# Gated cross-attention and gated feed-forward block over eight batches

A Trainium2 kernel in raw Bass, and a series of changes to it. Each change is traced through the code, then its result is given.

Five instruction streams in one `nc.Block()` process `NB` = 8 batches, and every stream walks `r` from -2 to 9 in 32 steps per iteration, with `r` = 2 to 5 inside `eng.Fori(1, 3)`. `OFF` and `there` skew the stages, so that in iteration `r` the early stages work on batch `r + 2` while the down projection, the final add and the store work on batch `r - 2`. The tensor engine forms projections, scores, weighted sums and the feed-forward in PSUM, the vector and scalar engines evacuate and split the results into high and low fp16 parts, Pool does small elementwise work such as `split_low` and the final add, and the sync engine issues the DMAs. Order between the streams comes from semaphores that count upwards, such as `c_ready` and `c_free` with `C_USES` = 20 uses per batch. The output tile `yt` is written by `down_b` on the vector engine, gets `x2` added by Pool, is stored by the sync engine, and is guarded by `stored`, which starts with an increment of 16 so that batch `b` waits for `16 * (b + 1)`.

## The inputs

The reference program's inputs, by name, type and shape:

~~~text
x: float32 [8, 256, 512]
ctx_2048: float32 [8, 256, 512]
mask_SxS2_bc0: bool [256, 256]
mask_BxS2_bk0: bool [8, 256]
g_xattn: float32 [1]
g_ffn: float32 [1]
L0_xattn_Wq: float32 [512, 512]
L0_xattn_bq: float32 [512]
L0_xattn_Wk: float32 [128, 512]
L0_xattn_bk: float32 [128]
L0_xattn_Wv: float32 [128, 512]
L0_xattn_bv: float32 [128]
L0_xattn_Wo: float32 [512, 512]
L0_xattn_bo: float32 [512]
L0_ffn_gate_w: float32 [512, 1536]
L0_ffn_up_w: float32 [512, 1536]
L0_ffn_down_w: float32 [1536, 512]
L0_ffn_gate_scale: float32 [1536]
L0_ffn_up_scale: float32 [1536]
L0_ffn_down_scale: float32 [512]
~~~

## The kernel

This version passes the check below. Parts that the changes do not touch are left out, as marked.

~~~python
import concourse.bass as bass
from concourse import mybir
from contextlib import ExitStack
NB, L, D = 8, 256, 512
H, G, HD = 32, 8, 16
HPG = H // G
F = 1536
P = 128
TT = L // P
KT = D // P
FT = F // P
PAIRS = H // 2
KV = G * HD
SX = 4.0
SWQK = 16.0
SWVO = 256.0
SQK = SX * SWQK
SSC = SQK * SQK * 4.0
SM = 2048.0
SA = 64.0
SF = 64.0
BIG = 1.0e30
STEPS = 32
PIECES = {
# ... lines 25 to 35 left out
LATE = [("fsplit", 11)]
OFF = {"down_a": -2, "down_b": -2, "kv": 1, "recip": -1, "stats1": 2, "shift1": 2, "norm1": 2, "spread": -1,
       "split_att": -1, "xT": 2, "out": -1, "q": 2, "stats2": -1, "shift2": -1, "norm2": -1, "x2T": -1, "cT": 2,
       "gu": -1, "fsplit": -1}
A_USES = 7
C_USES = 20
SETUP_USES = 12
def past(eng, sem, count):
    if not isinstance(count, int) or count > 0:
        eng.wait_ge(sem, count)
def place(j):
    at = L * (2 * (j % 2) + j // 2)
    return slice(at, at + L)
def there(r, off):
    return not isinstance(r, int) or 0 <= r + off < NB
def xattn_ffn(nc, x, ctx, mask_qk, mask_pad, g_att, g_ffn, Wq, bq, Wk, bk, Wv, bv, Wo, bo,
              gate_w, up_w, down_w, gate_s, up_s, down_s, ident_in, spread_in, out):
    f32, f16, f8, u8 = mybir.dt.float32, mybir.dt.float16, mybir.dt.float8e4, mybir.dt.uint8
    ALU, ACT, AX = mybir.AluOpType, mybir.ActivationFunctionType, mybir.AxisListType
    es = ExitStack()
    with es:
        def sb(name, shape, dt):
            return es.enter_context(nc.sbuf_tensor(name, shape, dt))
        def sem(name):
            return es.enter_context(nc.semaphore(name))
# ... lines 61 to 71 left out
        mhalf = sb("mhalf", [P, 2], f32)
        mask_u8 = sb("mask_u8", [P, TT, L], u8)
        mask_q, mask_k = sb("mask_q", [P, TT, L], f32), sb("mask_k", [P, TT, L], f32)
        padr_u8 = sb("padr_u8", [P, NB, L], u8)
        padc_u8, padc_all = sb("padc_u8", [NB * TT, P], u8), sb("padc_all", [P, NB * TT], f32)
        row_bq = NB * TT
        row_bk, row_gs = row_bq + KT, row_bq + KT + 1
        row_us = row_gs + FT
# ... lines 80 to 98 left out
        at_h, at_l = sb("at_h", [P, KT, L], f16), sb("at_l", [P, KT, L], f16)
        xb, x2, x2n = sb("xb", [P, TT, D], f32), sb("x2", [P, TT, D], f32), sb("x2n", [P, TT, D], f32)
        h2_h, h2_l = sb("h2_h", [P, KT, L], f16), sb("h2_l", [P, KT, L], f16)
        th, ga = sb("th", [P, 2, L], f32), sb("ga", [P, L], f32)
        ff = sb("ff", [P, 4, L], f32)
        f_h, f_l = sb("f_h", [P, FT, L], f16), sb("f_l", [P, FT, L], f16)
        yt = sb("yt", [P, TT, D], f32)
        bst = [sb(f"bst{i}", [P, TT, 6], f32) for i in range(2)]
        mv = [sb(f"mv{i}", [P, TT, 2], f32) for i in range(2)]
        ve = [sb(f"ve{i}", [P, TT], f32) for i in range(2)]
        rs = [sb(f"rs{i}", [P, TT], f32) for i in range(2)]
        nb_ = [sb(f"nb{i}", [P, TT], f32) for i in range(2)]
        st_q = un[:, :, :].rearrange("p (t a) l -> p t (a l)", t=KT)
        st_k = att_u[:, 0:2, :].rearrange("p a l -> p (a l)")
        st_v = att_u[:, 2:4, :].rearrange("p a l -> p (a l)")
        mask_f = att[:, 0:TT, :]
        st_f = [f[:, :, :].rearrange("p c l -> p (c l)").bitcast(f32) for f in (f_h, f_l)]
        sc = [es.enter_context(nc.psum_tensor(f"sc{i}", [P, 2 * D], f32)) for i in range(2)]
        av = es.enter_context(nc.psum_tensor("av", [P, D], f32))
        pa = es.enter_context(nc.psum_tensor("pa", [P, D], f32))
        pc = [es.enter_context(nc.psum_tensor(f"pc{i}", [P, D], f32)) for i in range(2)]
        q_dram = nc.dram_tensor("q_scratch", [2, D, L], f16, kind="Internal").ap()
        k_dram = nc.dram_tensor("k_scratch", [2, KV, L], f16, kind="Internal").ap()
        ld_ident, ld_wq, ld_wk, ld_wv, ld_wo = sem("ld_ident"), sem("ld_wq"), sem("ld_wk"), sem("ld_wv"), sem("ld_wo")
        ld_mask, ld_small, ld_rows = sem("ld_mask"), sem("ld_small"), sem("ld_rows")
        ld_f = [sem("ld_f0"), sem("ld_f1")]
        f8_done = sem("f8_done")
        ld_x, ld_c, ld_xb = sem("ld_x"), sem("ld_c"), sem("ld_xb")
        set_ready, set_high, set_free = sem("set_ready"), sem("set_high"), sem("set_free")
        sm_rows, masks_f, consts_dve, consts_pool, tanh_g = sem("sm_rows"), sem("masks_f"), sem("consts_dve"), sem("consts_pool"), sem("tanh_g")
        a_ready, a_high, a_free = sem("a_ready"), sem("a_high"), sem("a_free")
        c_ready, c_free = sem("c_ready"), sem("c_free")
        stats = [sem("stats1"), sem("stats2")]
        bnagg = [sem("bnagg1"), sem("bnagg2")]
        vareps = [sem("vareps1"), sem("vareps2")]
        rstd = [sem("rstd1"), sem("rstd2")]
        shift = [sem("shift1"), sem("shift2")]
        normed = [sem("normed1"), sem("normed2")]
        q_out, qs_in, k_out, ks_in = sem("q_out"), sem("qs_in"), sem("k_out"), sem("ks_in")
        mq_ready, mq_sum, padc_ready = sem("mq_ready"), sem("mq_sum"), sem("padc_ready")
        m_ready, m_free, t_ready, t_free = sem("m_ready"), sem("m_free"), sem("t_ready"), sem("t_free")
        exp_done, av_ready, un_ready = sem("exp_done"), sem("av_ready"), sem("un_ready")
        mr_ready, mr_high, mr_free, mr_in = sem("mr_ready"), sem("mr_high"), sem("mr_free"), sem("mr_in")
        den_in, att_in = sem("den_in"), [sem("att_in0"), sem("att_in1")]
        recip_done, rd_high, rd_ready = sem("recip_done"), sem("rd_high"), sem("rd_ready")
        at_high, at_ready = sem("at_high"), sem("at_ready")
        xb_ready = sem("xb_ready")
        x2_high = sem("x2_high")
        tanh_done, ga_done, ff_high, fl_ready = sem("tanh_done"), sem("ga_done"), sem("ff_high"), sem("fl_ready")
        y_ready, stored = sem("y_ready"), [sem("stored0"), sem("stored1")]
        sp_passed, pool_passed, dve_passed, pe_passed = (sem(n) for n in ("sp_passed", "pool_passed", "dve_passed",
                                                                          "pe_passed"))
        mask_qk, mask_pad = mask_qk.bitcast(u8), mask_pad.bitcast(u8)
        x_v = x.rearrange("b (t p) f -> b p t f", p=P)
        c_v = ctx.rearrange("b (t p) f -> b p t f", p=P)
        o_v = out.rearrange("b (t p) f -> b t p f", p=P)
        slabs = ([(gate_w[k * P:(k + 1) * P, :], wg8[:, k, :]) for k in range(KT)]
                 + [(up_w[k * P:(k + 1) * P, :], wu8[:, k, :]) for k in range(KT)]
                 + [(down_w[3 * k * P:3 * (k + 1) * P, :].rearrange("(c p) n -> p c n", p=P),
                     wd8[:, 3 * k:3 * k + 3, :]) for k in range(KT)])
        def iterations(eng, steps):
            for r in (-2, -1, 0, 1):
                steps(r, r % 2)
            with eng.Fori(1, 3) as j:
                for odd in (0, 1):
                    steps(2 * j + odd, odd)
            for r in (6, 7, 8, 9):
                steps(r, r % 2)
        def pieces(r, step):
            for name, n in PIECES[step]:
                if name == "mrow":
                    off = 0 if n == 1 else 1
                else:
                    off = OFF[name]
                if there(r, off):
                    yield name, n, r + off
        def m_unit(r, step):
            u, k = step // 4, step % 4
            if k > 1:
                return None
            off, g = (0, 5 + u) if u < 3 else (1, u - 3)
            return (off, g, k) if there(r, off) else None
        block = es.enter_context(nc.Block())
        @block.sync
        def _(sp):
            def passed(s, n):
                past(sp, s, n)
                if not isinstance(n, int):
                    sp.sem_inc(sp_passed, 1)
            sp.dma_start(xin[:, :, :], x_v[0]).then_inc(ld_x, 16)
            sp.dma_start(ident[:, :], ident_in).then_inc(ld_ident, 16)
            sp.dma_start(st_q[:, :, :], Wq.rearrange("(t p) i -> p t i", p=P)).then_inc(ld_wq, 16)
            sp.dma_start(cin[:, :, :], c_v[0]).then_inc(ld_c, 16)
            sp.dma_start(st_k[:, :], Wk).then_inc(ld_wk, 16)
            sp.dma_start(st_v[:, :], Wv).then_inc(ld_wv, 16)
            sp.dma_start(mask_u8[:, :, :], mask_qk.rearrange("(t p) k -> p t k", p=P)).then_inc(ld_mask, 16)
            sp.dma_start(padc_u8[:, :], mask_pad.rearrange("b (t p) -> (b t) p", p=P)).then_inc(ld_mask, 16)
            sp.dma_start(rows_in[row_bq:row_bk, :], bq.rearrange("(t p) -> t p", p=P)).then_inc(ld_mask, 16)
            sp.dma_start(rows_in[row_bk:row_gs, :], bk.rearrange("(t p) -> t p", p=P)).then_inc(ld_mask, 16)
            sp.dma_start(rows_in[row_gs:row_us, :], gate_s.rearrange("(t p) -> t p", p=P)).then_inc(ld_mask, 16)
            sp.dma_start(rows_in[row_us:row_us + FT, :], up_s.rearrange("(t p) -> t p", p=P)).then_inc(ld_mask, 16)
            sp.dma_start(bv_b[:, :], bv.partition_broadcast(P)).then_inc(ld_small, 16)
            sp.dma_start(tg[:, 0:1], g_att.partition_broadcast(P)).then_inc(ld_small, 16)
            sp.dma_start(tg[:, 1:2], g_ffn.partition_broadcast(P)).then_inc(ld_small, 16)
            sp.dma_start(spread[:, :, :], spread_in).then_inc(ld_small, 16)
            sp.dma_start(tgbo[:, :], bo.partition_broadcast(P)).then_inc(ld_small, 16)
            sp.dma_start(dsb[:, :], down_s.partition_broadcast(P)).then_inc(ld_small, 16)
            sp.dma_start(padr_u8[:, :, :], mask_pad.partition_broadcast(P)).then_inc(ld_rows, 16)
            for s in range(2):
                sp.dma_start(st_f[s][:, :], slabs[s][0]).then_inc(ld_f[s], 16)
            sp.wait_ge(set_ready, 4)
            sp.dma_start(st_q[:, :, :], Wo.rearrange("(t p) i -> p t i", p=P)).then_inc(ld_wo, 16)
            for t in range(TT):
                sp.sem_inc(stored[t], 16)
            def slab(s):
                sp.wait_ge(f8_done, s - 1)
                dst = st_f[s % 2][:, :]
                if s >= 2 * KT:
                    dst = dst.rearrange("p (c n) -> p c n", c=3)
                sp.dma_start(dst, slabs[s][0]).then_inc(ld_f[s % 2], 16)
            def steps(r, par):
                for step in range(STEPS):
                    if step == 0 and there(r, 2) and not (isinstance(r, int) and r == -2):
                        passed(normed[0], 2 * (r + 2))
                        sp.dma_start(xin[:, :, :], x_v[r + 2]).then_inc(ld_x, 16)
                    if step == 0 and there(r, -1):
                        passed(un_ready, 8 * r)
                        passed(recip_done, r - 1)
                        for j in range(HPG):
                            sp.dma_start(den[G * j:G * j + G, :],
                                         un[32 * j + HD:32 * j + HD + 1, :, :]).then_inc(den_in, 16)
                        gather(r - 1, 1)
                    if step == 1 and there(r, 1):
                        b = r + 1
                        passed(q_out, 32 * (b + 1))
                        passed(t_ready, 16 * r)
                        for hf in range(2):
                            for s in range(3):
                                src = q_dram[(0, 1, 0)[s]].rearrange("(p f d) n -> f d p n", f=2, d=HD)[hf]
                                sp.dma_start(qs[1 - par][64 * hf + HD * s:64 * hf + HD * (s + 1), :, :],
                                             src).then_inc(qs_in, 16)
                    if step == 2 and there(r, 2) and not (isinstance(r, int) and r == -2):
                        passed(a_ready, 7 * (r + 1) + 6)
                        sp.dma_start(cin[:, :, :], c_v[r + 2]).then_inc(ld_c, 16)
                    if step == 3 and there(r, 1):
                        b = r + 1
                        passed(a_free, 7 * b + 7)
                        passed(ks_in, 96 * b)
                        sp.dma_start(k_dram[0], kh[:, :]).then_inc(k_out, 16)
                        sp.dma_start(k_dram[1], kl[:, :]).then_inc(k_out, 16)
                        passed(k_out, 32 * (b + 1))
                        if isinstance(b, int) and b < 2:
                            sp.wait_ge(sm_rows, 1)
                        for hf in range(2):
                            for s in range(3):
                                src = k_dram[(0, 0, 1)[s]].rearrange("(g d) n -> d g n", d=HD)
                                sp.dma_start(ks[1 - par][64 * hf + HD * s:64 * hf + HD * (s + 1), :, :],
                                             src).then_inc(ks_in, 16)
                    if step in (4, 8) and there(r, -2):
                        t = step // 4 - 1
                        passed(y_ready, 2 * (r - 2) + t + 1)
                        sp.dma_start(o_v[r - 2][t], yt[:, t, :]).then_inc(stored[t], 16)
                    if step in (14, 30) and there(r, 0 if step == 14 else 1):
                        half, b = (1, r) if step == 14 else (0, r + 1)
                        p_ = par if step == 14 else 1 - par
                        passed(mr_free, 2 * b + half + 1)
                        for v, rows in ((0, nm_h), (1, nm_l)):
                            for hf in range(2):
                                row = 64 * hf + 3 * HD + v
                                sp.dma_start(qs[p_][row:row + 1, 8 * half:8 * half + 8, :],
                                             rows[8 * hf:8 * hf + 8, :]).then_inc(mr_in, 16)
                    if step == 16 and there(r, 2):
                        b = r + 2
                        passed(a_free, 7 * b + 4)
                        passed(qs_in, 96 * b)
                        sp.dma_start(q_dram[0].rearrange("(t p) n -> p t n", p=P), qh[:, :, :]).then_inc(q_out, 16)
                        sp.dma_start(q_dram[1].rearrange("(t p) n -> p t n", p=P), ql[:, :, :]).then_inc(q_out, 16)
                    if step == 16 and there(r, 0):
                        passed(c_free, C_USES * (r - 1) + 4)
                        sp.dma_start(xb[:, :, :], x_v[r]).then_inc(ld_xb, 16)
                    if step == 17 and there(r, 0):
                        passed(un_ready, 8 * r + 4)
                        gather(r, 0)
                    if isinstance(r, int) and (r == -1 or r == 0 and step < 16) and step % 4 == 3:
                        slab(2 + (step // 4 if r == -1 else 8 + step // 4)) if (r == 0 or step // 4 < 8) and \
                            2 + (step // 4 if r == -1 else 8 + step // 4) < len(slabs) else None
                if isinstance(r, int) and r == 9:
                    for t in range(TT):
                        sp.wait_ge(stored[t], 16 * (NB + 1))
            def gather(b, half):
                passed(c_free, C_USES * (b - 1) + 2)
                for gp in range(2):
                    for j in range(HPG):
                        at = 64 * gp + HD * j
                        sp.dma_start(att_u[at:at + HD, 2 * half:2 * half + 2, :],
                                     un[32 * j:32 * j + HD, 4 * half + gp:4 * half + 4:2, :]).then_inc(att_in[half], 16)
            iterations(sp, steps)
        @block.gpsimd
        def _(pool):
            def passed(s, n):
                past(pool, s, n)
                if not isinstance(n, int):
                    pool.sem_inc(pool_passed, 1)
            pool.memset(mhalf[:, :], -0.5)
            for i in range(2):
                last = pool.memset(va[i][:, :, :, HD:32], 1.0)
            last.then_inc(consts_pool, 1)
            pool.wait_ge(consts_pool, 1)
            def power(which, count):
                passed(vareps[which], count)
                pool.tensor_tensor(rs[which][:, :], ve[which][:, :], mhalf[:, :], ALU.pow).then_inc(rstd[which], 1)
            def pad_row(b, p_):
                if isinstance(b, int) and b == 0:
                    pool.wait_ge(ld_rows, 16)
                    pool.wait_ge(masks_f, 4)
                passed(m_ready, 16 * (b - 1))
                pool.tensor_copy(padrow[:, :], padr_u8[:, b, :]).then_inc(mq_sum, 1)
                passed(mq_sum, 2 * b + 1)
                pool.tensor_scalar(padrow[:, :], padrow[:, :], -BIG, None, ALU.mult).then_inc(mq_sum, 1)
                passed(mq_sum, 2 * b + 2)
                passed(m_free, 16 * (b - 1))
                for t in range(TT):
                    pool.tensor_tensor(mq[p_][:, t, :], mask_q[:, t, :], padrow[:, :], ALU.add).then_inc(mq_ready, 1)
            def steps(r, par):
                for step in range(STEPS):
                    if step == 0 and there(r, -2):
                        split_low(r - 2, 11)
                    if step == 2 and there(r, 1):
                        passed(mq_ready, 2 * (r + 1)) if not isinstance(r, int) or r >= 0 else None
                        pad_row(r + 1, 1 - par)
                    if step in (3, 7) and there(r, -2):
                        t = step // 4
                        passed(c_free, C_USES * (r - 2) + 19 + t)
                        pool.tensor_tensor(yt[:, t, :], yt[:, t, :], x2[:, t, :], ALU.add).then_inc(y_ready, 1)
                    if step == 5 and there(r, 2):
                        power(0, r + 3)
                    if step == 12 and there(r, 0):
                        pass
# ... lines 337 to 355 left out
            def split_low(b, c):
                passed(ff_high, FT * b + c + 1)
                if c == 0:
                    passed(c_ready, C_USES * b)
                pool.tensor_tensor(f_l[:, c, :], ff[:, c % 4, :], f_h[:, c, :], ALU.subtract).then_inc(fl_ready, 1)
# ... lines 361 to 363 left out
            def high(dst, src, scale, s, n):
                act.wait_ge(set_ready, n)
                act.activation(dst, src, ACT.Copy, scale=scale).then_inc(s, 1)
            act.wait_ge(ld_small, 96)
            act.activation(tg[:, :], tg[:, :], ACT.Tanh).then_inc(tanh_g, 1)
            def set_up(lo, hi):
                for n in range(lo, hi):
                    bank = sc[n % 4 // 2][:, D * (n % 2):D * (n % 2) + D]
                    if n < 4:
                        high(wq_h[:, n, :], bank, SWQK, set_high, n + 1)
                    elif n == 4:
                        high(wk_h[:, :, :], bank, SWQK, set_high, n + 1)
                    elif n == 5:
                        high(wv_h[:, :, :], bank, SWVO, set_high, n + 1)
                    elif n >= 8:
                        high(wo_h[:, n - 8, :], bank, SWVO, set_high, n + 1)
            def to_f8(s):
                act.wait_ge(ld_f[s % 2], 16 * (s // 2 + 1))
                src = st_f[s % 2][:, :]
                if s >= 2 * KT:
                    src = src.rearrange("p (c n) -> p c n", c=3)
                act.activation(slabs[s][1], src, ACT.Copy, saturate=False).then_inc(f8_done, 1)
# ... lines 386 to 454 left out
            def split_high(b, c):
                act.wait_ge(c_free, C_USES * b + c + 7)
                if c == 0:
                    past(act, c_ready, C_USES * b)
                act.activation(f_h[:, c, :], ff[:, c % 4, :], ACT.Copy).then_inc(ff_high, 1)
            def sums(b, g):
                act.wait_ge(av_ready, 8 * b + g + 1)
                past(act, att_in[g // 4], 128 * b)
                past(act, den_in, 64 * b)
                act.activation(un[:, g, :], av[:, 0:L], ACT.Copy).then_inc(un_ready, 1)
            iterations(act, steps)
        @block.vector
        def _(dve):
            def passed(s, n):
                past(dve, s, n)
                if not isinstance(n, int):
                    dve.sem_inc(dve_passed, 1)
            for i in range(2):
                for hf in range(2):
# ... lines 474 to 476 left out
            dve.tensor_copy(mask_f[:, :, :], mask_u8[:, :, :]).then_inc(masks_f, 1)
            dve.tensor_copy(rows_in[0:NB * TT, :], padc_u8[:, :]).then_inc(masks_f, 1)
            dve.wait_ge(masks_f, 1)
            dve.tensor_scalar(mask_q[:, :, :], mask_f[:, :, :], -BIG, None, ALU.mult).then_inc(masks_f, 2)
# ... lines 481 to 510 left out
            def tile_stats(which, b, t, src):
                dve.bn_stats(bst[which][:, t, :], src[:, t, :]).then_inc(stats[which], 1)
            def piece(name, n, b, par):
# ... lines 514 to 552 left out
                            op0=ALU.mult, op1=ALU.add)
                    last.then_inc(a_free, 1)
                if name == "mrow":
                    dve.wait_ge(mr_high, 2 * b + n + 1)
                    dve.scalar_tensor_tensor(out=nm_l[:, :], in0=av[0:H // 2, 0:L], scalar=-1.0 / SM, in1=nm_h[:, :],
                                             op0=ALU.mult, op1=ALU.subtract).then_inc(mr_free, 1)
                if name == "recip":
                    dve.wait_ge(den_in, 64 * (b + 1))
                    dve.reciprocal(rden[:, :], den[:, :]).then_inc(recip_done, 1)
                    dve.wait_ge(recip_done, b + 1)
                    past(dve, c_ready, C_USES * (b - 1) + 2)
                    dve.tensor_scalar(rd[0:H, :], rden[:, :], SA, None, ALU.mult).then_inc(rd_high, 1)
                    dve.wait_ge(rd_high, b + 1)
                    dve.scalar_tensor_tensor(out=rd[H:2 * H, :], in0=rden[:, :], scalar=SA, in1=rd[0:H, :], op0=ALU.mult,
                                             op1=ALU.subtract).then_inc(rd_ready, 1)
                if name == "spread":
                    dve.wait_ge(c_ready, C_USES * b + n + 1)
                    dve.wait_ge(att_in[n], 128 * (b + 1))
                    dve.tensor_tensor(att[:, 2 * n:2 * n + 2, :], pc[n][:, :].rearrange("p (k l) -> p k l", k=2),
                                      att_u[:, 2 * n:2 * n + 2, :], ALU.mult).then_inc(c_free, 1)
                if name == "split_att":
                    dve.wait_ge(at_high, 2 * b + n + 1)
                    dve.tensor_tensor(at_l[:, 2 * n:2 * n + 2, :], att[:, 2 * n:2 * n + 2, :], at_h[:, 2 * n:2 * n + 2, :],
                                      ALU.subtract).then_inc(at_ready, 1)
                if name == "out":
                    dve.wait_ge(c_ready, C_USES * b + n + 3)
                    dve.wait_ge(xb_ready, b + 1)
                    past(dve, y_ready, 2 * b)
                    dve.scalar_tensor_tensor(out=x2[:, n, :], in0=pc[n][:, :], scalar=tgo[:, :], in1=xb[:, n, :],
                                             op0=ALU.mult, op1=ALU.add).then_inc(c_free, 1)
                    dve.wait_ge(c_free, C_USES * b + n + 3)
                    tile_stats(1, b, n, x2)
                    if n == 1:
                        variance(1, b)
                if name == "x2T":
                    dve.wait_ge(x2_high, 2 * b + n + 1)
                    dve.tensor_tensor(h2_l[:, 2 * n:2 * n + 2, :], pc[n][:, :].rearrange("p (k l) -> p k l", k=2),
                                      h2_h[:, 2 * n:2 * n + 2, :], ALU.subtract).then_inc(c_free, 1)
                if name == "gu":
                    past(dve, c_free, C_USES * b + n + 6)
                    dve.wait_ge(tanh_done, FT * b + n + 1)
                    dve.scalar_tensor_tensor(out=ga[:, :], in0=th[:, n % 2, :], scalar=1.0, in1=pc[n % 2][:, 0:L],
                                             op0=ALU.add, op1=ALU.mult).then_inc(ga_done, 1)
                    dve.wait_ge(ga_done, FT * b + n + 1)
                    past(dve, fl_ready, FT * b + n - 3)
                    dve.scalar_tensor_tensor(out=ff[:, n % 4, :], in0=pc[n % 2][:, L:2 * L], scalar=fuse_s[:, n:n + 1],
                                             in1=ga[:, :], op0=ALU.mult, op1=ALU.mult).then_inc(c_free, 1)
                if name == "down_b":
                    dve.wait_ge(c_ready, C_USES * b + n + 19)
                    dve.wait_ge(stored[n], 16 * (b + 1))
                    dve.tensor_tensor(yt[:, n, :], pc[n][:, :], dsb[:, :], ALU.mult).then_inc(c_free, 1)
            def variance(which, b):
                passed(stats[which], 2 * (b + 1))
                for t in range(TT):
                    last = dve.bn_aggr(mv[which][:, t, :], bst[which][:, t, :])
                last.then_inc(bnagg[which], 1)
                dve.wait_ge(bnagg[which], b + 1)
                dve.tensor_scalar(ve[which][:, :], mv[which][:, :, 1], 1e-5, 1.0 / (SX * SX), ALU.add,
                                  ALU.mult).then_inc(vareps[which], 1)
            def steps(r, par):
                if isinstance(r, int) and r == -2:
                    dve.wait_ge(ld_x, 16)
                    piece("stats1", 0, 0, 0)
                    dve.wait_ge(rstd[0], 1)
                    piece("shift1", 0, 0, 0)
                    set_up()
                for step in range(STEPS):
                    u, k = step // 4, step % 4
                    unit = m_unit(r, step)
                    if unit is not None:
                        off, g, t = unit
                        b, p_ = r + off, (par if off == 0 else 1 - par)
                        past(dve, mq_ready, 2 * (b + 1))
                        past(dve, m_free, 16 * b + 2 * g + t - 1)
                        passed(m_ready, 16 * b + 2 * g + t + 1)
                        for j in range(HPG):
                            pair, hf = 2 * g + j // 2, j % 2
                            col = 16 * (g // 4) + 8 * hf + pair % 8
                            last = dve.tensor_tensor_reduce(junk[:, HPG * t + j, :], sc[k][:, place(j)], mq[p_][:, t, :], 1.0,
                                                            -3.4e38, ALU.add, ALU.max, mx[:, t, col:col + 1])
                        last.then_inc(m_free, 1)
                    if k > 1 and there(r, 0):
                        kt = k - 2
                        past(dve, padc_ready, r + 1)
                        dve.wait_ge(t_ready, 16 * r + 2 * u + kt + 1)
                        past(dve, av_ready, 8 * r + u - 1)
                        dve.scalar_tensor_tensor(
                            out=ws[:, 2 * (u % 2) + kt, :, :], in0=sc[kt][:, :].rearrange("p (j l) -> p j l", j=HPG),
                            scalar=padc[par][:, kt:kt + 1], in1=mask_k[:, kt:kt + 1, :].broadcast_to([P, HPG, L]),
                            op0=ALU.add, op1=ALU.add).then_inc(t_free, 1)
                    before = r if step else r - 1
                    for name, n, b in pieces(before, (step - 1) % STEPS):
                        if isinstance(r, int) and r == -2 and name in ("stats1", "shift1"):
                            continue
                        piece(name, n, b, 1 - par if name == "kv" else par)
            iterations(dve, steps)
        @block.tensor
        def _(pe):
            mm = pe.matmul
            THREE = lambda wh, wl, dh, dl: ((wh, dh), (wh, dl), (wl, dh))
# ... lines 653 to 680 left out
            def a_bank(b, use):
                past(pe, a_free, A_USES * b + use)
            def c_bank(b, use):
                past(pe, c_free, C_USES * b + use - 1)
                return pc[use % 2]
# ... lines 686 to 698 left out
            def scores(b, g, kt, p_):
                if g in (0, 4) and kt == 0:
                    pe.wait_ge(mr_in, 64 * (2 * b + g // 4 + 1))
                past(pe, t_free, 16 * b + 2 * g + kt - 1)
                done = 16 * b + 2 * (g + 5) + kt + 1
                past(pe, m_free, min(done, 16 * NB) if isinstance(done, int) else done)
                for j in range(HPG):
                    pair, at = 2 * g + j // 2, 64 * (j % 2)
                    last = mm(sc[kt][:, place(j)], ks[p_][at:at + 3 * HD + 2, g, kt * P:(kt + 1) * P],
                              qs[p_][at:at + 3 * HD + 2, pair, :], start=True, stop=True)
                last.then_inc(t_ready, 1)
            def weighted(b, g, p_):
                pe.wait_ge(exp_done, 16 * b + 2 * g + 2)
                past(pe, un_ready, 8 * b + g)
                rows = 2 * b + (1 if g < 3 else 2 if g < 7 else 3)
                past(pe, mr_free, min(rows, 2 * NB) if isinstance(rows, int) else rows)
                for kt in range(TT):
                    for j in range(HPG):
                        last = mm(av[32 * j:32 * (j + 1), 0:L], va[p_][:, kt, g, :],
                                  ws[:, 2 * (g % 2) + kt, 2 * (j % 2) + j // 2, :],
                                  start=kt == 0, stop=kt == TT - 1)
                last.then_inc(av_ready, 1)
            def piece(name, n, b):
# ... lines 722 to 790 left out
                if name == "gu":
# ... lines 792 to 796 left out
                    if not isinstance(b, int):
                        pe.sem_inc(pe_passed, 1)
                    for i, w in enumerate((wg8, wu8)):
                        for k in range(KT):
# ... lines 801 to 804 left out
                if name in ("down_a", "down_b"):
                    half = name == "down_b"
                    if not half:
                        c_bank(b, 18 + n)
                    if n == 0:
                        pe.wait_ge(fl_ready, FT * b + (FT if half else FT // 2))
                    if not isinstance(b, int):
                        pe.sem_inc(pe_passed, 1)
                    for c in range(FT // 2 * half, FT // 2 * (half + 1)):
                        for s, d in enumerate((f_h, f_l)):
                            last = mm(pc[n][:, :], d[:, c, n * P:(n + 1) * P], wd8[:, c, :], start=c == 0 and s == 0,
                                      stop=c == FT - 1 and s == 1)
                    if half:
                        last.then_inc(c_ready, 1)
            def steps(r, par):
                if isinstance(r, int) and r == -2:
                    set_up()
                for step in range(STEPS):
                    u, k = step // 4, step % 4
                    if step == 0 and there(r, -1):
                        weighted(r - 1, 7, 1 - par)
                    if k == 0 and u and there(r, 0):
                        weighted(r, u - 1, par)
                    unit = m_unit(r, step)
                    if unit is not None:
                        off, g, t = unit
                        maxima(r + off, g, t, par if off == 0 else 1 - par, k)
                    if k > 1 and there(r, 0):
                        scores(r, u, k - 2, par)
                    for name, n, b in pieces(r, step):
                        piece(name, n, b)
            iterations(pe, steps)
_INS = ["x", "ctx_2048", "mask_SxS2_bc0", "mask_BxS2_bk0", "g_xattn", "g_ffn", "L0_xattn_Wq", "L0_xattn_bq",
        "L0_xattn_Wk", "L0_xattn_bk", "L0_xattn_Wv", "L0_xattn_bv", "L0_xattn_Wo", "L0_xattn_bo", "L0_ffn_gate_w",
        "L0_ffn_up_w", "L0_ffn_down_w", "L0_ffn_gate_scale", "L0_ffn_up_scale", "L0_ffn_down_scale"]
def kernel(**inputs):
    import numpy as np
    import concourse.bacc as bacc
    from concourse.bass_utils import run_bass_kernel_spmd
    nc = bacc.Bacc("TRN2", target_bir_lowering=False, num_devices=1)
    arrays, args = {}, []
    to = np.zeros((2, H, KT, P), np.float16)
    for g in range(G):
        for j in range(HPG):
            at = 64 * (g % 2) + HD * j
            to[:, j * G + g, g // 2, at:at + HD] = 1.0
    consts = {"ident": np.eye(P, dtype=np.float32), "spread": to.reshape(2 * H, KT, P)}
    for name in _INS + list(consts):
        a = np.ascontiguousarray(inputs[name] if name in inputs else consts[name])
        if a.dtype == np.bool_:
            a = a.view(np.uint32)
        arrays[f"in_{name}"] = a
        args.append(nc.dram_tensor(f"in_{name}", a.shape, mybir.dt.from_np(a.dtype), kind="ExternalInput").ap())
    args.append(nc.dram_tensor("out_x", (NB, L, D), mybir.dt.float32, kind="ExternalOutput").ap())
    xattn_ffn(nc, *args)
    r = run_bass_kernel_spmd(nc, [arrays], core_ids=[0])
    return r.results[0]["out_x"]
~~~

## The check

Each version is built for the chip and then run in the instruction-level simulator with its race detector on. The run must end, and the outputs must be finite and agree with the reference within bounds. A version can fail by a data race (a PSUM bank conflict among them), a semaphore race, a deadlock, NaN or inf, wrong values, a read of memory that it has not written, or a refusal by the build. The simulator fills memory that was never written with NaN and refuses most reads of bytes that still belong to an earlier tile.

## Change 1, to the kernel above

~~~diff
--- before.py
+++ after.py
@@ -148,7 +148,6 @@
         y_ready, stored = sem("y_ready"), [sem("stored0"), sem("stored1")]
         sp_passed, pool_passed, dve_passed, pe_passed = (sem(n) for n in ("sp_passed", "pool_passed", "dve_passed",
                                                                           "pe_passed"))
-        mask_qk, mask_pad = mask_qk.bitcast(u8), mask_pad.bitcast(u8)
         x_v = x.rearrange("b (t p) f -> b p t f", p=P)
         c_v = ctx.rearrange("b (t p) f -> b p t f", p=P)
         o_v = out.rearrange("b (t p) f -> b t p f", p=P)
@@ -208,8 +207,6 @@
                 sp.dma_start(st_f[s][:, :], slabs[s][0]).then_inc(ld_f[s], 16)
             sp.wait_ge(set_ready, 4)
             sp.dma_start(st_q[:, :, :], Wo.rearrange("(t p) i -> p t i", p=P)).then_inc(ld_wo, 16)
-            for t in range(TT):
-                sp.sem_inc(stored[t], 16)
             def slab(s):
                 sp.wait_ge(f8_done, s - 1)
                 dst = st_f[s % 2][:, :]
@@ -284,7 +281,7 @@
                             2 + (step // 4 if r == -1 else 8 + step // 4) < len(slabs) else None
                 if isinstance(r, int) and r == 9:
                     for t in range(TT):
-                        sp.wait_ge(stored[t], 16 * (NB + 1))
+                        sp.wait_ge(stored[t], 16 * NB)
             def gather(b, half):
                 passed(c_free, C_USES * (b - 1) + 2)
                 for gp in range(2):
@@ -599,7 +596,7 @@
                                              in1=ga[:, :], op0=ALU.mult, op1=ALU.mult).then_inc(c_free, 1)
                 if name == "down_b":
                     dve.wait_ge(c_ready, C_USES * b + n + 19)
-                    dve.wait_ge(stored[n], 16 * (b + 1))
+                    past(dve, stored[n], 16 * b)
                     dve.tensor_tensor(yt[:, n, :], pc[n][:, :], dsb[:, :], ALU.mult).then_inc(c_free, 1)
             def variance(which, b):
                 passed(stats[which], 2 * (b + 1))
@@ -852,7 +849,7 @@
     for name in _INS + list(consts):
         a = np.ascontiguousarray(inputs[name] if name in inputs else consts[name])
         if a.dtype == np.bool_:
-            a = a.view(np.uint32)
+            a = a.view(np.uint8)
         arrays[f"in_{name}"] = a
         args.append(nc.dram_tensor(f"in_{name}", a.shape, mybir.dt.from_np(a.dtype), kind="ExternalInput").ap())
     args.append(nc.dram_tensor("out_x", (NB, L, D), mybir.dt.float32, kind="ExternalOutput").ap())
~~~

The change passes the masks as uint8 from the host instead of bitcasting them in the kernel, and removes the initial increments of `stored` while lowering both waits on it by 16. Two things are to be checked: whether `down_b` overwrites `yt[:, n, :]` only after the previous batch's store of it has landed, and whether `mask_qk` and `mask_pad` reach their DMAs as uint8 with unchanged shapes.

`down_b` writes `yt[:, n, :]`, Pool adds `x2` in place and raises `y_ready`, and SP's store of that tile adds 16 to `stored[n]`. With the `sem_inc` lines gone, `stored[n]` starts at 0. For batch 0 the count `16 * b` is 0 and no store precedes it; for batch 7 it is 112, the sum of seven stores. Store `b` cannot contribute early: it needs `y_ready` at `2 * b + n + 1`, which Pool raises after `c_free` reaches `20 * b + 19 + n`, an increment of this same `down_b`. So 16·b means that stores 0 to `b - 1` have all landed. The final `16 * NB` is 128, from eight stores at `r` = 2 to 9.

A boolean takes one byte, so `a.view(np.uint8)` leaves the masks 256 × 256 and 8 × 256, and `from_np` declares them uint8. The views become 128 × 2 × 256, 16 × 128 and 128 × 8 × 256, the shapes of `mask_u8`, `padc_u8` and `padr_u8`. Source and destination are both uint8, so no cast is asked of SP's queue.

Verdict: it passes the check.

Result: the version passed the check.

## Change 2, on top of change 1

~~~diff
--- before.py
+++ after.py
@@ -596,7 +596,7 @@
                                              in1=ga[:, :], op0=ALU.mult, op1=ALU.mult).then_inc(c_free, 1)
                 if name == "down_b":
                     dve.wait_ge(c_ready, C_USES * b + n + 19)
-                    past(dve, stored[n], 16 * b)
+                    dve.wait_ge(stored[n], 16 * (b + 1))
                     dve.tensor_tensor(yt[:, n, :], pc[n][:, :], dsb[:, :], ALU.mult).then_inc(c_free, 1)
             def variance(which, b):
                 passed(stats[which], 2 * (b + 1))
~~~

The change makes `down_b` on the vector engine wait for `stored[n]` at `16 * (b + 1)`, for every batch, in place of `16 * b`. Two things are to be checked: whether increments issued before batch `b`'s own store can bring `stored[n]` to `16 * (b + 1)`, and whether that store's wait on `y_ready` can be met independently of this `down_b` write of `yt`.

In the version it starts from, no line increments `stored` at the start, so `stored[0]` is 0 when batch 0 reaches `down_b` in iteration `r` = 2. The new `dve.wait_ge(stored[n], 16 * (b + 1))` asks for 16. The only increment is `sp.dma_start(o_v[r - 2][t], yt[:, t, :]).then_inc(stored[t], 16)`, and its first execution is the store of batch 0 itself. Nothing issued earlier can supply the 16.

That store stands behind `passed(y_ready, 2 * (r - 2) + t + 1)`, which is 1. Pool raises `y_ready` after `passed(c_free, C_USES * (r - 2) + 19 + t)`, which is 19. Batch 0 has given `c_free` 2 from `spread`, 2 from `out`, 2 from `x2T` and 12 from `gu`: 18. The nineteenth is the `then_inc(c_free, 1)` of the very `tensor_tensor` held by the new wait.

The circle closes: DVE waits for SP's store, the store for Pool's add, the add for DVE. SP's step 3 wait for `a_free` at 28, ahead of that store, also counts increments from DVE's stream. The kernel deadlocks at batch 0's `down_b`.

Verdict: it deadlocks.

Result: the version deadlocked.

~~~text
DeadlockException: Deadlock detected!
simulate(): machine quiescent with 7 timeline(s) still parked — deadlock:
  Core 0: DVE waits for SP, SP waits for DVE.
  The program has branches, so an instruction said to be still to come may never run.
  Core 0: DVE is stuck at I-3233 (TensorTensor, kernel.py:600): stored0 (Sem172) is 0 and must be >= 16. SP I-335 (DMACopy, kernel.py:257) would add 16, but comes 15 instructions after I-310, where SP is stuck; 5 more instructions would add to it.
  Core 0: SP is stuck at I-310 (EventSemaphore, just before kernel.py:244): a_free (Sem124) is 27 and must be >= 28. DVE I-3248 (TensorScalarPtr, kernel.py:546) would add 1, but comes 7 instructions after I-3233, where DVE is stuck; 14 more instructions would add to it.
[cut]
~~~

## Change 3, on top of change 1

~~~diff
--- before.py
+++ after.py
@@ -281,7 +281,7 @@
                             2 + (step // 4 if r == -1 else 8 + step // 4) < len(slabs) else None
                 if isinstance(r, int) and r == 9:
                     for t in range(TT):
-                        sp.wait_ge(stored[t], 16 * NB)
+                        sp.wait_ge(stored[t], 16 * (NB + 1))
             def gather(b, half):
                 passed(c_free, C_USES * (b - 1) + 2)
                 for gp in range(2):
~~~

The change raises the sync engine's final wait on each `stored[t]` from `16 * NB` to `16 * (NB + 1)`. Two things are to be checked: whether the increments of `stored[t]` over the whole run add up to `16 * (NB + 1)`, and whether the wait `16 * b` in `down_b` counts from the same starting value of `stored` as this final wait.

The store `sp.dma_start(o_v[r - 2][t], yt[:, t, :]).then_inc(stored[t], 16)` runs at step 4 for `t` = 0 and at step 8 for `t` = 1, wherever `there(r, -2)` holds. That is `r` = 2 to 5 in `Fori(1, 3)` and `r` = 6 to 9 unrolled: eight stores per tile. The version it starts from has no `sem_inc` on `stored`, so each semaphore ends at 8 × 16 = 128. The new final wait asks for `16 * (NB + 1)`, which is 144.

In `down_b`, `past(dve, stored[n], 16 * b)` asks for 0 at batch 0 and 112 at batch 7, the sum of the stores before that batch. Those counts start from zero and are met, so all eight batches are computed and stored. The final wait counts as though `stored` had begun at 16.

SP reaches it after its last store, with `r == 9`, and halts on `stored[0]` at 128 against 144. No store remains to be issued, so SP's stream never finishes, the block cannot close, and the kernel deadlocks with its outputs already written.

Verdict: it deadlocks.

Result: the version deadlocked.

~~~text
DeadlockException: Deadlock detected!
simulate(): machine quiescent with 5 timeline(s) still parked — deadlock:
  The program has branches, so an instruction said to be still to come may never run.
  Core 0: SP is stuck at I-667 (EventSemaphore, just after kernel.py:257): stored0 (Sem172) is 128 and must be >= 144. Everything found on this core that adds to it has run; SP I-663 (DMACopy, kernel.py:257) is the last in program order.
  Core 0: DVE is stuck at I-9543 (EventSemaphore, just after kernel.py:600): barrier_Pool_Activation_PE_DVE_SP_release (Sem97) is 0 and must be >= 1. PL I-9548 (EventSemaphore) would add 4, but comes 1 instruction after I-9547, where PL is stuck.
[cut]
~~~
